# A change to a kernel

A Trainium2 kernel in Tile. Each change is traced through the code before it is run; then its result is given, and at the end why.

## The inputs

From the reference program:

~~~python
kernel_name = 'mk_adaln_d1_jaxref_r4_bd4b18'
~~~

The reference program's inputs, by name, type and shape:

~~~text
L0_attn_x: float32 [8, 1024, 256]
L0_attn_A: float32 [256, 256]
L0_attn_B: float32 [256, 256]
L0_attn_C: float32 [256, 256]
L0_attn_gamma: float32 [256]
L0_attn_beta: float32 [256]
L0_ffn_wf: float32 [256, 256]
L0_ffn_uf: float32 [256, 256]
L0_ffn_bf: float32 [256]
L0_ffn_wi: float32 [256, 256]
L0_ffn_ui: float32 [256, 256]
L0_ffn_bi: float32 [256]
L0_ffn_wc: float32 [256, 256]
L0_ffn_uc: float32 [256, 256]
L0_ffn_bc: float32 [256]
L0_ffn_wo: float32 [256, 256]
L0_ffn_uo: float32 [256, 256]
L0_ffn_bo: float32 [256]
L0_ffn_in_c: float32 [256]
L0_c: float32 [8, 256]
L0_wmod: float32 [256, 1536]
~~~

## The kernel

This version passes the check below.

~~~python
from collections import deque
from contextlib import ExitStack
import concourse.bass as bass
import concourse.tile as tile
from concourse import mybir
from concourse.masks import make_identity
from concourse._compat import with_exitstack
F32 = mybir.dt.float32
I32 = mybir.dt.int32
AF = mybir.ActivationFunctionType
ALU = mybir.AluOpType
AX = mybir.AxisListType
PSUM = bass.MemoryType.PSUM
DRAM = bass.MemoryType.DRAM
P = 128
NB = 8
S = 1024
D = 256
KC = D // P
J = 16
L = S // J
WARM = 52
UNIT = 8
GROUP = 16
NGROUP = L // GROUP
TOL = 2.0 ** -20
EPS = 1e-5
IDLE = 3
FLOOR = 0.25
W32 = 32
Q = P // W32
@with_exitstack
def adaln_kernel(
    ctx: ExitStack,
    tc: tile.TileContext,
    x: bass.AP,
    A: bass.AP,
    B: bass.AP,
    C: bass.AP,
    gamma: bass.AP,
    beta: bass.AP,
    wf: bass.AP,
    uf: bass.AP,
    bf: bass.AP,
    wi: bass.AP,
    ui: bass.AP,
    bi: bass.AP,
    wc: bass.AP,
    uc: bass.AP,
    bc: bass.AP,
    wo: bass.AP,
    uo: bass.AP,
    bo: bass.AP,
    in_c: bass.AP,
    c: bass.AP,
    wmod: bass.AP,
    out: bass.AP,
):
    nc = tc.nc
    ctx.enter_context(tc.manual_schedule())
    const = ctx.enter_context(tc.tile_pool(name="const", bufs=1))
    big = ctx.enter_context(tc.tile_pool(name="big", bufs=1))
    ld = ctx.enter_context(tc.tile_pool(name="ld", bufs=6))
    late = ctx.enter_context(tc.tile_pool(name="late", bufs=1))
    gates_p = ctx.enter_context(tc.tile_pool(name="gates_p", bufs=5))
    cpool = ctx.enter_context(tc.tile_pool(name="cpool", bufs=2))
    small = ctx.enter_context(tc.tile_pool(name="small", bufs=3))
    dram = ctx.enter_context(tc.tile_pool(name="dram", bufs=1, space=DRAM))
    psum = ctx.enter_context(tc.tile_pool(name="psum", bufs=3, space=PSUM))
    def bank(shape, name, tag="mm"):
        n = 1
        for v in shape[1:]:
            n *= v
        t = psum.tile([P, 512], F32, tag=tag, name=name, bufs=2 if tag == "rec" else 3)[: shape[0], :n]
        if len(shape) == 3:
            t = t.rearrange("p (a b) -> p a b", a=shape[1])
        return t
    def rec_bank(wide=False):
        return bank([P, KC, NB * J], "rec", "mm" if wide else "rec")
    def load_tile(name):
        return ld.tile([P, 2, D], F32, tag="ld", name=name)
    T = big.tile([P, KC, NB, L * J], F32, name="T")
    H = big.tile([P, KC, NB, L * J], F32, name="H")
    E = big.tile([P, KC, NB, J + 1], F32, name="E")
    def at_step(s):
        return slice(s * J, (s + 1) * J)
    idle = gates_p.tile([P, 2, D], F32, tag="gate", name="idle")
    nc.vector.memset(idle[:, 0, :], 0.0)
    idle_ps = bank([P, D], "idle_ps", "rec")
    def idle_mm():
        nc.tensor.matmul(idle_ps, idle[:, 0, :P], idle[:, 0, :], start=True, stop=True)
    for _ in range(IDLE):
        idle_mm()
    ident = const.tile([P, P], F32, name="ident")
    make_identity(nc, ident)
    mhalf = const.tile([P, 4], F32, name="mhalf")
    nc.gpsimd.memset(mhalf, -0.5)
    ones = const.tile([P, 1], F32, name="ones")
    nc.gpsimd.memset(ones, 1.0)
    nc.gpsimd.memset(E, 0.0)
    wT = {n: const.tile([P, KC, D], F32, name=f"{n}T") for n in
          ("A", "B", "C", "wf", "uf", "wi", "ui", "wc", "uc", "wo", "uo")}
    bias = {n: const.tile([P, KC], F32, name=f"{n}_col") for n in ("bf", "bi", "bc", "in_c")}
    first = {n: const.tile([P, KC], F32, name=f"{n}_first") for n in ("bf", "bi", "bc")}
    bo_bc = const.tile([P, D], F32, name="bo_bc")
    mods = const.tile([P, 4, NB], F32, name="mods")
    gg = const.tile([P, NB, D], F32, name="gg")
    gbeta = const.tile([P, NB, D], F32, name="gbeta")
    gb = const.tile([P, NB, D], F32, name="gb")
    scT = const.tile([P, KC, NB], F32, name="scT")
    scR = const.tile([P, KC, P], F32, name="scR")
    rows = dram.tile([3, NB * D], F32, name="rows")
    h1_rows = dram.tile([NB, S, D], F32, name="h1_rows")
    h2_rows = dram.tile([NGROUP * NB, Q, P, 2 * D // Q], F32, name="h2_rows")
    def unit_rows(t, b, u):
        rows = t[b].rearrange("(j s) d -> j s d", j=J)[:, u * UNIT : (u + 1) * UNIT]
        return rows if u >= 2 * (NGROUP - 1) else rows.rearrange("j s d -> s j d")
    def by_step(t):
        return t.rearrange("b (j s) d -> (b j) s d", j=J)
    def x_place(u):
        spots = {2: (0, 2), 3: (0, 3), 4: (1, 3)}
        if u == 0:
            return [gates_p.tile([P, 2, D], F32, tag="gate", name="x0") for _ in range(4)]
        if u == 1:
            return [cpool.tile([P, 2, D], F32, tag="c", name="x1") for _ in range(2)]
        if u in spots:
            k, pair = spots[u]
            t = H[:, k, :, pair * 2 * P : (pair + 1) * 2 * P]
        else:
            t = {5: gg, 6: gbeta, 7: gb}[u]
        return [t[:, :4, :], t[:, 4:, :]]
    def load_mod(col, queue):
        w = load_tile(f"wm_{col}")
        queue.dma_start(w, wmod[:, col * D : (col + 1) * D].rearrange("(k p) j -> p k j", p=P))
        return w
    def load_weight(src, name, queue):
        w = load_tile(f"{name}_nat")
        queue.dma_start(w, src.rearrange("(o p) i -> p o i", p=P))
        return w
    def silu_c():
        pair = load_tile("c_sb")
        c_sb, sig = pair[:NB, 0, :], pair[:NB, 1, :]
        nc.scalar.dma_start(c_sb, c)
        return c_sb, sig
    def silu_t(c_sb, sig):
        nc.scalar.activation(sig, c_sb, AF.Sigmoid)
        nc.vector.tensor_tensor(sig, c_sb, sig, ALU.mult)
        ps = bank([P, KC, NB], "scT_ps")
        for k in range(KC):
            nc.tensor.transpose(ps[:, k, :], sig[:, k * P : (k + 1) * P], ident[:NB, :NB])
        idle_mm()
        nc.vector.tensor_copy(
            scR.rearrange("p k (b j) -> p k b j", b=NB),
            ps.unsqueeze(3).to_broadcast([P, KC, NB, J]),
        )
        nc.scalar.copy(scT, ps)
    def mod_rows(w, i):
        ps = bank([P, D], f"row_ps_{i}", "gate")
        for k in range(KC):
            nc.tensor.matmul(ps, scR[:, k, :], w[:, k, :], start=(k == 0), stop=(k == KC - 1))
        if i == 0:
            nc.scalar.copy(row_mod[:, 0, :], ps)
        else:
            nc.scalar.add(row_mod[:, 1, :], ps, 1.0)
    def mod_cols(w, i, j0):
        ps = bank([P, 2, NB], f"mod_ps_{i}", "gate")
        for o in range(KC):
            for k in range(KC):
                nc.tensor.matmul(
                    ps[:, o, :], w[:, k, o * P : (o + 1) * P], scT[:, k, :],
                    start=(k == 0), stop=(k == KC - 1),
                )
            if o == KC - 1:
                dst = mods[:, j0 + 2 * i : j0 + 2 * i + 2, :]
                if i == 0:
                    nc.scalar.copy(dst, ps)
                else:
                    nc.scalar.add(dst, ps, 1.0)
            yield 4
    def gate_rows(wa, wb, gm):
        ps = bank([NB, 2, D], "gate_ps", "gate")
        for g, w in enumerate((wa, wb)):
            for k in range(KC):
                nc.tensor.matmul(
                    ps[:, g, :], scT[:, k, :], w[:, k, :], start=(k == 0), stop=(k == KC - 1)
                )
        sgn, mag = load_tile("sgn")[:NB, :, :], load_tile("mag")[:NB, :, :]
        nc.vector.tensor_scalar(sgn, ps, 0.0, 2.0, ALU.is_ge, ALU.mult)
        nc.vector.tensor_scalar(sgn, sgn, -1.0, None, ALU.add)
        yield
        nc.vector.tensor_tensor(mag, sgn, ps, ALU.mult)
        yield
        nc.vector.scalar_tensor_tensor(mag, mag, FLOOR, sgn, ALU.max, ALU.mult)
        yield
        for i in range(2):
            nc.vector.tensor_tensor(sgn[:, i, :], mag[:, 0, :], gm[:, i, :], ALU.mult)
        for i, src in enumerate((sgn[:, 0, :], sgn[:, 1, :], mag[:, 1, :])):
            nc.sync.dma_start(rows[i].rearrange("(b d) -> b d", b=NB), src)
    def spread(i):
        dst = (gbeta, gg, gb)[i]
        nc.sync.dma_start(dst.rearrange("p b d -> p (b d)"), rows[(1, 0, 2)[i]].partition_broadcast(P))
    def transposed(name, w, tag, copy=None):
        ps = bank([P, KC, D], f"{name}_ps", tag)
        for k in range(KC):
            for o in range(KC):
                nc.tensor.transpose(
                    ps[:, k, o * P : (o + 1) * P], w[:, o, k * P : (k + 1) * P], ident
                )
            if k == KC - 1:
                (copy or nc.scalar.copy)(wT[name], ps)
            yield 2
    def whole(parts):
        for _ in parts:
            pass
    def first_bias():
        for n, w in (("bf", "uf"), ("bi", "ui"), ("bc", "uc")):
            ps = bank([P, KC], f"{n}_ps", "gate")
            for m in range(KC):
                for k in range(KC):
                    nc.tensor.matmul(
                        ps[:, m : m + 1], wT[w][:, k, m * P : (m + 1) * P],
                        bias["in_c"][:, k : k + 1], start=(k == 0), stop=(k == KC - 1),
                    )
            for m in range(KC):
                nc.scalar.activation(
                    first[n][:, m : m + 1], ps[:, m : m + 1], AF.Identity,
                    bias=bias[n][:, m : m + 1],
                )
            yield 8
    def stats(dst, src, tag):
        st = small.tile([P, 6], F32, tag=f"st{tag}", name=f"st{tag}")
        nc.vector.bn_stats(st, src)
        nc.vector.bn_aggr(dst, st)
    def rstd_of(mv, n, tag):
        v = small.tile([P, n], F32, tag=f"v{tag}", name=f"v{tag}")
        nc.vector.tensor_scalar(v, mv[:, :, 1], EPS, None, ALU.add)
        r = small.tile([P, n], F32, tag=f"r{tag}", name=f"r{tag}", bufs=6)
        nc.gpsimd.tensor_tensor(r, v, mhalf[:, :n], ALU.pow)
        return r
    class FirstNorm:
        def __init__(self, keep=False):
            self.keep, self.tiles, self.ends, self.known, self.tp = keep, [], {}, {}, {}
        def load(self, s0, t):
            n = t.shape[1]
            nc.sync.dma_start(t, by_step(x)[:, s0 : s0 + n, :])
            self.tiles += [(s0 + q, t[:, q, :]) for q in range(n)]
            if self.keep:
                self.ends[s0 + n - 1] = (s0, t)
        def load_unit(self, u, parts=None):
            for i, t in enumerate(x_place(u)):
                if parts is None or i in parts:
                    self.load(u * UNIT + i * t.shape[1], t)
        def measure(self, i):
            if i >= len(self.tiles):
                return
            n = 2 if i < UNIT else 4
            if i % n == 0:
                self.mv = small.tile([P, 4, 2], F32, tag="mv1", name="mv1", bufs=6)[:, :n, :]
            stats(self.mv[:, i % n, :], self.tiles[i][1], "1")
            if i % n == n - 1:
                r = rstd_of(self.mv, n, "1")
                for q in range(n):
                    self.known[i - i % n + q] = (self.mv[:, q, 0:1], r[:, q : q + 1])
        def shift(self, i):
            if i >= len(self.tiles):
                return
            row, (m, r) = self.tiles[i][1], self.known.pop(i)
            nc.vector.scalar_tensor_tensor(
                row, row, m, row_mod[:, 1, :], ALU.subtract, ALU.mult
            )
            nc.vector.scalar_tensor_tensor(row, row, r, row_mod[:, 0, :], ALU.mult, ALU.add)
            if self.tiles[i][0] in self.ends:
                s0, t = self.ends[self.tiles[i][0]]
                nc.sync.dma_start(by_step(h1_rows)[:, s0 : s0 + t.shape[1], :], t)
        def turn(self, i):
            if i >= len(self.tiles):
                return
            tp = self.tp[i] = bank([P, KC, P], "tp1", "gate")
            for k in range(KC):
                nc.tensor.transpose(
                    tp[:, k, :], self.tiles[i][1][:, k * P : (k + 1) * P], ident
                )
        def place(self, i):
            if i in self.tp:
                nc.scalar.copy(T[:, :, :, at_step(self.tiles[i][0])], split(self.tp.pop(i)))
    def seed_b(s, wide=False):
        ps = rec_bank(wide)
        for k in range(KC):
            for m in range(KC):
                nc.tensor.matmul(
                    ps[:, m, :], wT["B"][:, k, m * P : (m + 1) * P], T[:, k, :, at_step(s)],
                    start=(k == 0 and m == 0), stop=False, skip_group_check=True,
                )
        return ps
    def seed_h(s):
        ps = rec_bank()
        nc.scalar.copy(split(ps), H[:, :, :, at_step(s)])
        return ps
    def split(ps):
        return ps.rearrange("p k (b j) -> p k b j", b=NB)
    def keep_b(ps, s):
        nc.scalar.copy(H[:, :, :, at_step(s)], split(ps))
    def add_a(ps, src):
        for k in range(KC):
            for m in range(KC):
                nc.tensor.matmul(
                    ps[:, m, :], wT["A"][:, k, m * P : (m + 1) * P], src[:, k, :, :],
                    start=False, stop=(k == KC - 1), skip_group_check=True,
                )
    starts, ends = E[:, :, :, 0:J], E[:, :, :, 1 : J + 1]
    class Sweep:
        def __init__(self, keep, direct=0):
            self.keep, self.direct, self.src, self.ps = keep, direct, starts, {}
        def seed(self, s):
            if s < L and s not in self.ps:
                self.ps[s] = seed_b(s) if s < self.direct else seed_h(s)
        def step(self, s):
            ps = self.ps.pop(s)
            add_a(ps, self.src)
            self.seed(s + 1)
            if self.keep:
                dst = H[:, :, :, at_step(s)]
            elif s == L - 1:
                dst = ends
            else:
                dst = split(load_tile("h")[:, :, : NB * J])
            nc.scalar.activation(dst, split(ps), AF.Tanh)
            self.src = dst
    class Behind:
        def __init__(self):
            self.xt, self.py, self.r3, self.po, self.pre, self.o = {}, {}, {}, {}, {}, {}
            self.ct, self.ut, self.h1, self.turned = {}, {}, {}, {}
        def at(self, i):
            g, b = divmod(i, NB)
            return g, b, slice(g * 2 * P, (g + 1) * 2 * P)
        def load(self, i, halves=(0, 1), pool=None):
            g, b, _ = self.at(i)
            for name, to, src in (("xt", self.xt, x), ("h1", self.h1, h1_rows)):
                if i not in to:
                    if pool is None:
                        to[i] = load_tile(name)
                    else:
                        to[i] = pool.tile([P, 2, D], F32, tag="gate", name=name)
                for q in halves:
                    nc.sync.dma_start(to[i][:, q, :], unit_rows(src, b, 2 * g + q))
        def add_beta(self, i):
            g, b, _ = self.at(i)
            nc.gpsimd.tensor_tensor(
                self.xt[i], self.xt[i],
                gbeta[:, b, :].unsqueeze(1).to_broadcast([P, 2, D]), ALU.add,
            )
        def reorder(self, i):
            g, b, cols = self.at(i)
            if g < NGROUP - 1:
                return
            for k in range(KC):
                nc.gpsimd.tensor_copy(
                    T[:, k, b, cols].rearrange("p (q j s) -> p q j s", q=2, j=J),
                    H[:, k, b, cols].rearrange("p (q s j) -> p q j s", q=2, j=J),
                )
        def project(self, i, halves=(0, 1)):
            g, b, _ = self.at(i)
            h = T if g == NGROUP - 1 else H
            py = bank([P, len(halves), D], "py")
            self.py[i, halves] = py
            for n, q in enumerate(halves):
                cq = slice((2 * g + q) * P, (2 * g + q + 1) * P)
                for k in range(KC):
                    nc.tensor.matmul(
                        py[:, n, :], h[:, k, b, cq], wT["C"][:, k, :],
                        start=(k == 0), stop=(k == KC - 1),
                    )
        def norms(self, i, halves=(0, 1), aside=()):
            g, b, cols = self.at(i)
            py, xt, h1 = self.py.pop((i, halves)), self.xt[i], self.h1[i]
            n = len(halves)
            nc.vector.tensor_tensor(py, py, h1[:, halves[0] : halves[0] + n, :], ALU.add)
            mv = small.tile([P, 2, 2], F32, tag="mv2", name="mv2")[:, :n, :]
            for m in range(n):
                stats(mv[:, m, :], py[:, m, :], "2")
            r = rstd_of(mv, n, "2")
            for m, q in enumerate(halves):
                nc.vector.scalar_tensor_tensor(
                    T[:, q, b, cols], py[:, m, :], mv[:, m, 0:1], gg[:, b, :],
                    ALU.subtract, ALU.mult,
                )
            mv3 = small.tile([P, 2, 2], F32, tag="mv3", name="mv3")[:, :n, :]
            for m, q in enumerate(halves):
                row = xt[:, q, :] if halves == (0,) else H[:, q, b, cols]
                nc.vector.scalar_tensor_tensor(
                    row, T[:, q, b, cols], r[:, m : m + 1], xt[:, q, :], ALU.mult, ALU.add
                )
                stats(mv3[:, m, :], row, "3")
            r3 = rstd_of(mv3, n, "3")
            for t in aside:
                self.second_turn(t)
            nmr = small.tile([P, 2], F32, tag="nmr", name="nmr", bufs=6)[:, :n]
            for m, q in enumerate(halves):
                nc.vector.tensor_scalar(
                    nmr[:, m : m + 1], mv3[:, m, 0:1], r3[:, m : m + 1], -1.0, ALU.mult, ALU.mult
                )
                self.r3[i, q] = (nmr[:, m : m + 1], r3[:, m : m + 1])
        def second_rows(self, i):
            g, b, cols = self.at(i)
            row = gates_p.tile([P, 2 * D], F32, tag="gate", name="row")
            for q in range(2):
                nmr, r3 = self.r3.pop((i, q))
                nc.scalar.activation(
                    row.rearrange("p (a q k f) -> p q k a f", a=Q, q=2, k=KC)[:, q],
                    H[:, q, b, cols].rearrange("p (k a f) -> p k a f", k=KC, a=Q),
                    AF.Identity, bias=nmr, scale=r3,
                )
            nc.sync.dma_start(
                h2_rows[i].rearrange("a p e -> p a e"), row.rearrange("p (a e) -> p a e", a=Q)
            )
        def second_back(self, i):
            g, b, cols = self.at(i)
            nc.sync.dma_start(
                T[:, :, b, cols],
                h2_rows[i].rearrange("a (m t) e -> (a m) (t e)", t=Q)
                .rearrange("p (c e) -> p c e", c=KC),
            )
        def second_turn(self, i):
            g, b, cols = self.at(i)
            turned = self.turned[i] = gates_p.tile([P, KC, 2 * P], F32, tag="gate", name="turned")
            pieces = T[:, :, b, cols].rearrange("p c (t q k f) -> p k c t q f", t=2, q=2, k=KC)
            for k in range(KC):
                nc.vector.transpose(
                    turned[:, k, :].rearrange("p (q m c t) -> p c t q m", q=2, m=W32, c=2),
                    pieces[:, k],
                )
        def second(self, i):
            g, b, cols = self.at(i)
            turned = self.turned.pop(i)
            for k in range(KC):
                nc.scalar.activation(
                    T[:, k, b, cols], turned[:, k, :], AF.Identity,
                    bias=mods[:, k, b : b + 1], scale=mods[:, 2 + k, b : b + 1],
                )
        names = (("i", "wi", "ui", "bi", AF.Sigmoid), ("g", "wc", "uc", "bc", AF.Tanh),
                 ("f", "wf", "uf", "bf", AF.Sigmoid))
        def gates_x(self, i, which):
            g, b, cols = self.at(i)
            for n, w, u, bs, func in (self.names[q] for q in which):
                pre = self.pre[i, n] = bank([P, KC, 2 * P], f"p{n}", "gate")
                for m in range(KC):
                    for k in range(KC):
                        nc.tensor.matmul(
                            pre[:, m, :], wT[w][:, k, m * P : (m + 1) * P], T[:, k, b, cols],
                            start=(m == 0 and k == 0), stop=(b == 0 and k == KC - 1),
                            skip_group_check=True,
                        )
        def gates_c(self, i):
            g, b, cols = self.at(i)
            if b == 0:
                self.ct[g] = cpool.tile([P, KC, 2 * P], F32, tag="c", name="ct")
            ct, act = self.ct[g], {}
            for n, w, u, bs, func in self.names:
                pre = self.pre.pop((i, n))
                if b > 0:
                    for m in range(KC):
                        for k in range(KC):
                            nc.tensor.matmul(
                                pre[:, m, :], wT[u][:, k, m * P : (m + 1) * P], ct[:, k, :],
                                start=False, stop=True, skip_group_check=True,
                            )
                act[n] = gates_p.tile([P, KC, 2 * P], F32, tag="gate", name=f"g{n}")
                col = (first if b == 0 else bias)[bs]
                for m in range(KC):
                    nc.scalar.activation(
                        act[n][:, m, :], pre[:, m, :], func, bias=col[:, m : m + 1]
                    )
            nc.gpsimd.tensor_tensor(act["i"], act["i"], act["g"], ALU.mult)
            if b == 0:
                for m in range(KC):
                    nc.vector.scalar_tensor_tensor(
                        ct[:, m, :], act["f"][:, m, :], bias["in_c"][:, m : m + 1],
                        act["i"][:, m, :], ALU.mult, ALU.add,
                    )
            else:
                nc.vector.tensor_tensor(act["f"], act["f"], ct, ALU.mult)
                nc.vector.tensor_tensor(ct, act["f"], act["i"], ALU.add)
        def last_c(self, g):
            ct = self.ct.pop(g)
            pu = bank([P, 2, D], "pu")
            for q in range(2):
                for k in range(KC):
                    nc.tensor.matmul(
                        pu[:, q, :], ct[:, k, q * P : (q + 1) * P], wT["uo"][:, k, :],
                        start=(k == 0), stop=(k == KC - 1),
                    )
            ut = self.ut[g] = late.tile([P, 2, D], F32, tag="ut", name="ut")
            nc.vector.tensor_tensor(ut, pu, bo_bc.unsqueeze(1).to_broadcast([P, 2, D]), ALU.add)
        def out_mm(self, i, tag="mm", split=False):
            g, b, cols = self.at(i)
            po = self.po[i] = []
            for q in range(2):
                cq = slice((2 * g + q) * P, (2 * g + q + 1) * P)
                if q == 0 or split:
                    new = bank([P, 2, D], "po", tag)
                po.append(new)
                for k in range(KC):
                    nc.tensor.matmul(
                        new[:, q, :], T[:, k, b, cq], wT["wo"][:, k, :],
                        start=(k == 0), stop=(k == KC - 1),
                    )
        def out_add(self, i):
            g, b, cols = self.at(i)
            o = self.o[i] = load_tile("o")
            nc.vector.tensor_tensor(o, self.po.pop(i)[0], self.ut[g], ALU.add)
            nc.scalar.activation(o, o, AF.Tanh)
        def out_tail(self, i):
            g, b, cols = self.at(i)
            o = self.o.pop(i)
            row = gb[:, b, :].unsqueeze(1).to_broadcast([P, 2, D])
            nc.vector.tensor_tensor(o, o, row, ALU.mult)
            nc.gpsimd.tensor_tensor(H[:, :, b, cols], H[:, :, b, cols], o, ALU.add)
            for q in range(2):
                self.store(i, q, nc.sync)
        def store(self, i, q, queue):
            g, b, cols = self.at(i)
            queue.dma_start(unit_rows(out, b, 2 * g + q), H[:, q, b, cols])
        def last_add(self, i):
            g, po = self.at(i)[0], self.po[i]
            for q in (slice(0, 1), slice(1, 2)) if i == NGROUP * NB - 1 else (slice(0, 2),):
                part, more = po[q.start][:, q, :], self.ut[g][:, q, :]
                nc.vector.tensor_tensor(part, part, more, ALU.add)
                nc.scalar.activation(part, part, AF.Tanh)
        def last_mul(self, i):
            g, b, cols = self.at(i)
            po, row = self.po.pop(i), gb[:, b, :].unsqueeze(1)
            if i < NGROUP * NB - 1:
                o = load_tile("o")
                nc.vector.tensor_tensor(o, po[0], row.to_broadcast([P, 2, D]), ALU.mult)
                nc.gpsimd.tensor_tensor(H[:, :, b, cols], H[:, :, b, cols], o, ALU.add)
                self.store(i, 0, nc.sync)
                return
            for q in range(2):
                half = po[q][:, q, :]
                nc.vector.tensor_tensor(half, half, row[:, 0, :], ALU.mult)
                nc.vector.tensor_tensor(H[:, q, b, cols], H[:, q, b, cols], half, ALU.add)
                self.store(i, q, nc.scalar)
        def finish(self, i0, ready):
            n = NGROUP * NB
            tags = ("gate", "rec", "mm")
            for i in range(i0 + 1, n):
                self.out_mm(i, tags[(i - i0) % 3], i == n - 1)
            ready()
            for i in range(i0, n + 1):
                if i < n - 1:
                    self.last_add(i)
                if i > i0 + 1 and i < n - 1:
                    self.store(i - 2, 1, nc.scalar)
                if i > i0:
                    self.last_mul(i - 1)
                if i == n - 1:
                    self.last_add(i)
                    self.store(i - 2, 1, nc.scalar)
                    self.store(i - 1, 1, nc.sync)
        def run(self, sweep=None, make=None, compare=None, ready=lambda: None):
            n = NGROUP * NB
            lag = 3
            steps = deque(range(GROUP, L)) if sweep is not None else ()
            checks = []
            def step():
                if steps:
                    s = steps.popleft()
                    sweep.step(s)
                    if s == L - 1:
                        checks.append(compare())
            def have(i):
                return 0 <= i < n
            if sweep is None:
                self.load(0)
                self.add_beta(0)
            for t in range(n + lag):
                j, o = t - lag, t - lag - NB
                for check in checks:
                    next(check, None)
                later = have(t + 1) and (sweep is None or t + 1 >= lag)
                if have(t - 1):
                    self.second_rows(t - 1)
                if later:
                    self.load(t + 1)
                if have(t - 1):
                    self.second_back(t - 1)
                if have(j):
                    self.gates_c(j)
                if later:
                    self.reorder(t + 1)
                early = sweep is not None and t < lag
                if not early:
                    if have(t):
                        self.project(t)
                    step()
                else:
                    step()
                    self.project(t, (1,))
                    nc.gpsimd.tensor_copy(H[:, 0, self.at(t)[1], self.at(t)[2]], self.xt[t][:, 0, :])
                    self.norms(t, (1,))
                    step()
                    make(6 if t < lag - 1 else 99)
                    if have(j + 1):
                        self.gates_x(j + 1, (0,))
                    step()
                    make(6)
                    if have(j + 1):
                        self.gates_x(j + 1, (1,))
                    step()
                    if have(t - 1):
                        self.second_turn(t - 1)
                        self.second(t - 1)
                    make(4)
                if have(j + 1):
                    self.gates_x(j + 1, (2,) if early else (0, 1, 2))
                turn = [t - 1] if have(t - 1) and not early else []
                if have(t) and not early:
                    self.norms(t, aside=turn)
                for i in turn:
                    if not have(t):
                        self.second_turn(i)
                    self.second(i)
                if have(o):
                    self.out_mm(o)
                    self.out_add(o)
                if j == n - 1:
                    self.out_mm(o + 1, "gate")
                if have(j) and j % NB == NB - 1:
                    self.last_c(j // NB)
                if have(o - 1):
                    self.out_tail(o - 1)
                if j == n - 1:
                    self.out_tail(o)
                    self.finish(o + 1, ready)
                if later:
                    self.add_beta(t + 1)
                if not early:
                    step()
    c_sb, sig = silu_c()
    norm = FirstNorm(True)
    xs = [gates_p.tile([P, 2, D], F32, tag="gate", name="xs") for _ in range(2)]
    wm = [load_mod(0, nc.sync), load_mod(1, nc.scalar)]
    norm.load(L - WARM, xs[0])
    nat = {"B": load_weight(B, "B", nc.sync)}
    norm.load(L - WARM + 2, xs[1])
    nat["A"] = load_weight(A, "A", nc.sync)
    nat["C"] = load_weight(C, "C", nc.sync)
    for half, more in enumerate(((("wi", wi), ("wc", wc)), (("wf", wf), ("ui", ui), ("uc", uc)))):
        norm.load_unit(2, (half,))
        for n, w in more:
            nat[n] = load_weight(w, n, nc.sync)
    for u in range(3, UNIT):
        norm.load_unit(u)
    silu_t(c_sb, sig)
    row_mod = late.tile([P, 2, D], F32, tag="ut", name="row_mod")
    def between(*names):
        for n in names:
            whole(transposed(n, nat[n], "rec"))
    for i in range(2):
        norm.measure(i)
    for i in range(2):
        mod_rows(wm[i], i)
    for n in ("B", "A"):
        whole(transposed(n, nat[n], "mm"))
    for i in range(2):
        norm.shift(i)
        norm.measure(2 + i)
        norm.turn(i)
        if i == 0:
            between("C")
        norm.place(i)
    def gate_tables():
        wa, wb = load_mod(2, nc.sync), load_mod(5, nc.sync)
        gm = load_tile("gm")[:NB, :, :]
        nc.sync.dma_start(gm[:, 0, :], gamma.partition_broadcast(NB))
        nc.sync.dma_start(gm[:, 1, :], beta.partition_broadcast(NB))
        nc.sync.dma_start(bo_bc, bo.partition_broadcast(P))
        for n, v in (("bf", bf), ("bi", bi), ("bc", bc), ("in_c", in_c)):
            nc.sync.dma_start(bias[n], v.rearrange("(k p) -> p k", p=P))
        yield
        yield
        for _ in gate_rows(wa, wb, gm):
            yield
    def weights():
        todo = [(3, None), (4, None), ("uf", uf), (None, None), ("wo", wo), ("uo", uo)]
        ahead = deque()
        def fetch():
            while todo and len(ahead) < 4:
                n, w = todo.pop(0)
                if n is None:
                    ahead.append((n, None))
                elif w is None:
                    ahead.append((n, load_mod(n, nc.sync)))
                else:
                    ahead.append((n, load_weight(w, n, nc.sync)))
        fetch()
        yield 0
        while ahead:
            n, w = ahead.popleft()
            if n is None:
                parts = first_bias()
            elif n in (3, 4):
                parts = mod_cols(w, n - 3, 0)
            else:
                parts = transposed(n, w, "gate")
            yield from parts
            fetch()
    def make(records):
        while records > 0:
            n = next(made, None)
            if n is None:
                return
            records -= n
    tables, made = gate_tables(), weights()
    def ahead(i):
        norm.shift(i + 4)
        norm.measure(i + 8)
    ps = {}
    for i in range(2):
        s = L - WARM + i
        ps[s] = seed_b(s, True)
        if i == 0:
            src = H[:, :, :, at_step(0)]
            nc.scalar.activation(src, split(ps[s]), AF.Tanh)
        if i == 1:
            norm.place(2)
        keep_b(ps[s], s)
        between(*(("wi", "wc"), ("wf", "ui", "uc"))[i])
        norm.shift(i + 2)
        norm.measure(2 * i + 4)
        norm.measure(2 * i + 5)
        if i == 0:
            norm.turn(2)
    sweep = Sweep(True, direct=L - WARM)
    for s in range(L - WARM, L):
        m = s - (L - WARM)
        cur = ps.pop(s)
        if m == 2 * UNIT:
            norm.load_unit(0)
            norm.load_unit(1)
        if m > 0:
            add_a(cur, src)
            src = ends if s == L - 1 else H[:, :, :, at_step(s % (L - WARM))]
            nc.scalar.activation(src, split(cur), AF.Tanh)
        norm.turn(m + 3)
        norm.place(m + 3)
        ahead(m)
        if s + 2 < L:
            ps[s + 2] = seed_b(s + 2, True)
            keep_b(ps[s + 2], s + 2)
        else:
            sweep.seed(s + 2 - L)
        if s >= 33 and s % 3 == 0:
            next(tables, None)
    for _ in tables:
        pass
    behind = Behind()
    for s in range(GROUP):
        sweep.step(s)
        norm.turn(WARM + 3 + s)
        norm.place(WARM + 3 + s)
        ahead(WARM + s)
        if s == 0:
            next(made)
        if s == 1:
            for i in range(3):
                spread(i)
        if s == 5:
            for i in range(2):
                behind.load(i, (0,), gates_p)
        if s == UNIT:
            for i in range(2):
                behind.load(i, (1,))
                behind.add_beta(i)
            behind.load(2)
            behind.add_beta(2)
        if s in (10, 12, 14):
            behind.project((s - 10) // 2, (0,))
            behind.norms((s - 10) // 2, (0,))
        elif s >= L - WARM:
            make(6)
    flag = const.tile([1, 1], I32, name="flag")
    def compare():
        diff, near = load_tile("diff"), load_tile("near")
        diff, near = (
            t.rearrange("p k d -> p (k d)")[:, : KC * NB * J].rearrange("p (a j) -> p a j", j=J)
            for t in (diff, near)
        )
        nc.vector.tensor_tensor(
            diff, H[:, :, :, at_step(L - 1)].rearrange("p k b j -> p (k b) j"),
            E[:, :, :, 1:].rearrange("p k b j -> p (k b) j"), ALU.subtract,
        )
        nc.vector.tensor_scalar(near, diff, TOL, None, ALU.is_le)
        nc.vector.scalar_tensor_tensor(near, diff, -TOL, near, ALU.is_ge, ALU.mult)
        count = small.tile([P, 1], F32, tag="count", name="count")
        nc.vector.tensor_reduce(count, near, AX.XY, ALU.add)
        yield
        total = bank([1, 1], "total")
        nc.tensor.matmul(total, count, ones, start=True, stop=True)
        nc.vector.tensor_scalar(flag, total, float(P * KC * NB * J), None, ALU.not_equal)
    again = []
    def ready():
        again.append(nc.values_load(flag[0:1, 0:1], min_val=0, max_val=1))
        engines = [mybir.EngineType[n] for n in ("PE", "Activation", "DVE", "Pool", "SP")]
        tc.mark_branch_hint_location("again", "LikelyTaken", engines)
    behind.run(sweep, make, compare, ready)
    with tc.If(again[0] == 0, preferred_fallthrough_block=False, label="again") as once:
        pass
    with once.Else():
        row_mod = late.tile([P, 2, D], F32, tag="ut", name="row_mod")
        for i in range(2):
            mod_rows(load_mod(i, nc.sync), i)
        for u in range(L // UNIT):
            redo = FirstNorm()
            for q in range(0, UNIT, 2):
                redo.load(u * UNIT + q, load_tile("xs"))
            for i in range(UNIT):
                redo.measure(i)
            for i in range(UNIT):
                redo.shift(i)
                redo.turn(i)
                redo.place(i)
            for s in range(u * UNIT, (u + 1) * UNIT):
                keep_b(seed_b(s), s)
        for keep in (False, True):
            with tc.For_i(0, 1 if keep else J - 1, 1):
                again_sweep = Sweep(keep)
                again_sweep.seed(0)
                for s in range(L):
                    again_sweep.step(s)
        Behind().run()
_INS = ['L0_attn_x', 'L0_attn_A', 'L0_attn_B', 'L0_attn_C', 'L0_attn_gamma', 'L0_attn_beta',
        'L0_ffn_wf', 'L0_ffn_uf', 'L0_ffn_bf', 'L0_ffn_wi', 'L0_ffn_ui', 'L0_ffn_bi',
        'L0_ffn_wc', 'L0_ffn_uc', 'L0_ffn_bc', 'L0_ffn_wo', 'L0_ffn_uo', 'L0_ffn_bo',
        'L0_ffn_in_c', 'L0_c', 'L0_wmod']
_OUTS = [((NB, S, D), 'float32')]
def kernel(**inputs):
    import numpy as _np
    import concourse.bacc as _bacc
    import concourse.tile as _tile
    from concourse import mybir as _mybir
    from concourse.bass_utils import run_bass_kernel_spmd as _run
    nc = _bacc.Bacc("TRN2", target_bir_lowering=False, num_devices=1)
    arrays, args = {}, []
    for name in _INS:
        a = _np.ascontiguousarray(inputs[name])
        arrays[f"in_{name}_dram"] = a
        args.append(nc.dram_tensor(f"in_{name}_dram", a.shape, _mybir.dt.from_np(a.dtype), kind="ExternalInput").ap())
    for i, (shape, dtype) in enumerate(_OUTS):
        dt = _mybir.dt.from_np(_np.dtype(dtype))
        args.append(nc.dram_tensor(f"out_{i}_dram", shape, dt, kind="ExternalOutput").ap())
    with _tile.TileContext(nc) as tc:
        adaln_kernel(tc, *args)
    r = _run(nc, [arrays], core_ids=[0])
    got = tuple(r.results[0][f"out_{i}_dram"] for i in range(len(_OUTS)))
    return got[0]
~~~

## The check

Each version is built for the chip and then run in the instruction-level simulator with its race detector on. The run must end, and the outputs must be finite and agree with the reference within bounds. A version can fail by a data race, a semaphore race, a deadlock, NaN or inf, wrong values, a read of memory that it has not written, or a refusal by the build. The simulator fills memory that was never written with NaN and refuses most reads of bytes that still belong to an earlier tile. Tile gives a tile its slot at its first write; tiles of one tag take their slots in the order in which the code first writes them, while other ready work may be reordered; a deadlock over slots is found when the kernel is built.

## Change 1, to the kernel above

~~~diff
--- before.py
+++ after.py
@@ -413,6 +413,24 @@
             nc.sync.dma_start(
                 h2_rows[i].rearrange("a p e -> p a e"), row.rearrange("p (a e) -> p a e", a=Q)
             )
+        def near_rows(self, i):
+            g, b, cols = self.at(i)
+            for q in range(2):
+                nmr, r3 = self.r3.pop((i, q))
+                nc.scalar.activation(
+                    T[:, q, b, cols], H[:, q, b, cols], AF.Identity, bias=nmr, scale=r3
+                )
+        def near(self, i):
+            g, b, cols = self.at(i)
+            tp = bank([P, KC, 2 * P], "tp2")
+            for q in range(2):
+                for k in range(KC):
+                    nc.tensor.transpose(
+                        tp[:, k, q * P : (q + 1) * P],
+                        T[:, q, b, g * 2 * P + k * P : g * 2 * P + (k + 1) * P], ident,
+                    )
+            self.turned[i] = tp
+            self.second(i)
         def second_back(self, i):
             g, b, cols = self.at(i)
             nc.sync.dma_start(
@@ -570,56 +588,67 @@
                         checks.append(compare())
             def have(i):
                 return 0 <= i < n
+            def whole_norms(i):
+                self.project(i, (1,))
+                g, b, cols = self.at(i)
+                nc.gpsimd.tensor_copy(H[:, 0, b, cols], self.xt[i][:, 0, :])
+                self.norms(i, (1,))
+            def fill():
+                for i in range(2):
+                    step()
+                    whole_norms(i)
+                self.load(3)
+                step()
+                make(8)
+                step()
+                self.near_rows(0)
+                make(8)
+                step()
+                self.near(0)
+                self.project(2)
+                self.norms(2)
+                self.gates_x(0, (0,))
+                step()
+                self.near_rows(1)
+                self.gates_x(0, (1,))
+                step()
+                self.near(1)
+                self.gates_x(0, (2,))
+                self.add_beta(3)
+                step()
+                make(99)
             if sweep is None:
                 self.load(0)
                 self.add_beta(0)
-            for t in range(n + lag):
+            else:
+                fill()
+            for t in range(0 if sweep is None else lag, n + lag):
                 j, o = t - lag, t - lag - NB
                 for check in checks:
                     next(check, None)
-                later = have(t + 1) and (sweep is None or t + 1 >= lag)
-                if have(t - 1):
+                later = have(t + 1)
+                far = have(t - 1)
+                if far:
                     self.second_rows(t - 1)
                 if later:
                     self.load(t + 1)
-                if have(t - 1):
+                if far:
                     self.second_back(t - 1)
                 if have(j):
                     self.gates_c(j)
                 if later:
                     self.reorder(t + 1)
-                early = sweep is not None and t < lag
-                if not early:
-                    if have(t):
-                        self.project(t)
-                    step()
-                else:
-                    step()
-                    self.project(t, (1,))
-                    nc.gpsimd.tensor_copy(H[:, 0, self.at(t)[1], self.at(t)[2]], self.xt[t][:, 0, :])
-                    self.norms(t, (1,))
-                    step()
-                    make(6 if t < lag - 1 else 99)
-                    if have(j + 1):
-                        self.gates_x(j + 1, (0,))
-                    step()
-                    make(6)
-                    if have(j + 1):
-                        self.gates_x(j + 1, (1,))
-                    step()
-                    if have(t - 1):
-                        self.second_turn(t - 1)
-                        self.second(t - 1)
-                    make(4)
+                if have(t):
+                    self.project(t)
+                step()
                 if have(j + 1):
-                    self.gates_x(j + 1, (2,) if early else (0, 1, 2))
-                turn = [t - 1] if have(t - 1) and not early else []
-                if have(t) and not early:
-                    self.norms(t, aside=turn)
-                for i in turn:
-                    if not have(t):
-                        self.second_turn(i)
-                    self.second(i)
+                    self.gates_x(j + 1, (0, 1, 2))
+                if have(t):
+                    self.norms(t, aside=[t - 1] if far else [])
+                elif far:
+                    self.second_turn(t - 1)
+                if far:
+                    self.second(t - 1)
                 if have(o):
                     self.out_mm(o)
                     self.out_add(o)
@@ -634,8 +663,7 @@
                     self.finish(o + 1, ready)
                 if later:
                     self.add_beta(t + 1)
-                if not early:
-                    step()
+                step()
     c_sb, sig = silu_c()
     norm = FirstNorm(True)
     xs = [gates_p.tile([P, 2, D], F32, tag="gate", name="xs") for _ in range(2)]
@@ -682,7 +710,7 @@
         for _ in gate_rows(wa, wb, gm):
             yield
     def weights():
-        todo = [(3, None), (4, None), ("uf", uf), (None, None), ("wo", wo), ("uo", uo)]
+        todo = [("uf", uf), (3, None), (4, None), (None, None), ("wo", wo), ("uo", uo)]
         ahead = deque()
         def fetch():
             while todo and len(ahead) < 4:
@@ -771,14 +799,15 @@
         if s == UNIT:
             for i in range(2):
                 behind.load(i, (1,))
-                behind.add_beta(i)
+            behind.add_beta(0)
             behind.load(2)
-            behind.add_beta(2)
-        if s in (10, 12, 14):
-            behind.project((s - 10) // 2, (0,))
-            behind.norms((s - 10) // 2, (0,))
-        elif s >= L - WARM:
-            make(6)
+        if s in (10, 12):
+            i = (s - 10) // 2
+            behind.project(i, (0,))
+            behind.norms(i, (0,))
+            behind.add_beta(i + 1)
+        elif s > 10:
+            make(8 if s > 11 else 4)
     flag = const.tile([1, 1], I32, name="flag")
     def compare():
         diff, near = load_tile("diff"), load_tile("near")
~~~

### Trace

1. The hunks, in order.
 - New `near_rows(i)`: two ACT activations from H to `T[:, q, b, cols]`, popping `r3`. New `near(i)`: an "mm" bank `tp2`, four PE transposes of T, then `second(i)` reading PSUM.
 - `run`: the early branch (t = 0..2) becomes `fill()`. It touches tags "mm", "rec", "gate" and "ld", among others, and takes 8 sweep steps instead of 12. The loop then starts at t = 3.
 - `weights`: `todo` now begins with "uf", ahead of 3 and 4.
 - The GROUP loop: `add_beta` calls are spread out, the half norms run only for i = 0, 1, and `make` gets new budgets (4 at s=11, 8 at s=13..15).

2. `near_rows` and `near`: are the rows complete and the operands legal? `norms(0,(0,))` leaves its row in `xt[0][:,0,:]`, and `whole_norms` copies that into `H[:, 0, b, cols]`. `norms(0,(1,))` writes `H[:, 1, b, cols]`. Both `r3` keys exist when `near_rows(0)` runs. Each transpose takes 128 tokens by 128 features and writes feature-major into `tp[:, k, q*P:...]`. The tile is 2*256 = 512 fp32 per partition, one bank. The Trainium skill's PSUM page lets ScalarE read PSUM, so `second` reading `tp` is legal. `second` overwrites T only after all four transposes have read it, because it depends on `tp`. This closes.

3. Is beta added once per tile, and before use? At s=8 `add_beta(0)` runs. At s=10 `norms(0,(0,))` is followed by `add_beta(1)`, and at s=12 `norms(1,(0,))` by `add_beta(2)`. `add_beta(3)` is in `fill`, after `self.load(3)`, and `norms(3)` follows at t = 3. At t = 3, `later` loads tile 4 and adds its beta. Each tile gets it once.

4. Does the half norm at s=10 destroy T that a seed still needs? `norms(0,(0,))` writes `T[:, 0, 0, 0:256]`, steps 0..15. `sweep.step(10)` has already issued `seed_b(11)`, the last direct seed since `direct=12`. Closed by `self.seed(s + 1)` preceding it.

5. Do the sweep steps keep ahead of `project`? `fill` takes steps 16..23, and each t from 3 takes two. Before t = 8: 24 + 10 = 34, with 32 needed. Before t = 16: 24 + 26 = 50, with 48 needed. The `reorder(24)` at t = 23 needs 64: 24 + 40 = 64 after t = 22. `compare()` is appended at t = 22. Its first part runs at the start of t = 23, before `norms(24)` overwrites H, and its second part at t = 24. Closes.

6. The `made` generator, counted by hand. `next(made)` at s=0 fetches uf, 3, 4, None and yields 0.
 - s=11, `make(4)`: uf transposed, 2+2.
 - s=13, `make(8)`: wo fetched, then mod 3, 4+4.
 - s=14, `make(8)`: uo fetched, then mod 4, 4+4.
 - s=15, `make(8)`: `first_bias` "bf", 8.
 - `fill`, first `make(8)`: "bi". Second `make(8)`: "bc".
 That spends 4+24+16 = 44, exactly uf 4 + mods 16 + biases 24. Left over for `make(99)` are wo (4) and uo (4). `mods` and `wT["uf"]` are ready before their readers.

7. "ld" slots, 6. At the start of `fill`, xt2, h1 2, wo and uo are live. `load(3)` adds two, making six. `norms(2)` frees two before `load(4)`, and wo/uo would be freed by their transposes. No excess here.

8. "mm" slots, 3: py0, py1, tp2(0), py2, tp2(1). Each has its last reader (norms on DVE, or `second` on ACT) written in `fill` before the third tile after it needs a slot. No cycle.

9. "gate" PSUM slots, 3 by `bufs=2 if tag == "rec" else 3`. In `fill`:
 - `self.gates_x(0, (0,))` takes slot 1 for `pre[0,"i"]`.
 - `self.gates_x(0, (1,))` takes slot 2 for `pre[0,"g"]`.
 - `self.gates_x(0, (2,))` takes slot 3 for `pre[0,"f"]`.
 Who releases them? Only `gates_c(0)`, through `pre = self.pre.pop((i, n))` and its ACT activations. It is called at t = 3, after `fill` returns.

10. What lies between? `step()` uses "rec", and then `make(99)` runs. By step 6 this reaches `parts = transposed(n, w, "gate")` for wo, whose `bank([P, KC, D], ..., "gate")` asks for a fourth gate bank at its first PE transpose. That transpose waits for a `pre` tile to be released. The release needs the ACT activations of `gates_c(0)`. On ACT the written order is `nc.scalar.copy(wT["wo"], ps)`, the uo copy, `second_rows(2)`, then `gates_c(0)`. The wo copy waits for the wo transposes, so ACT never gets to `gates_c(0)`. The cycle is: PE transpose waits for slot, slot waits for ACT activation, ACT activation waits behind the copy, copy waits for PE transpose.

11. Could reordering rescue it? `gates_c(0)` has b = 0, so it needs no PE matmul and does not depend on wo. A scheduler free to hoist it could escape. The kernel enters `tc.manual_schedule()`, whose name points to the written order, and the Trainium skill's PSUM page describes the ScalarE queue as strict FIFO. In the version before, `make(6 if t < lag - 1 else 99)` at t = 2 drained wo and uo before `gates_x(0, (0,))` took any gate bank, so this situation did not arise.

12. Could one "gate" slot be spare? The banks total 3 mm + 2 rec + 3 gate = 8, all of PSUM, and tags do not share slots. None is spare.

13. Weighing: data flow, beta, sweep lead, "ld" and "mm" all close. The one fault is the fourth "gate" tile in `make(99)` while three `pre` tiles are held until `gates_c(0)`. In written order it is certain and arises while slots are assigned, before any value is computed. The forecast is a deadlock over PSUM slots, found at build.

Verdict before the run: it deadlocks (chance of passing: 4 in 100).

### Result

The version deadlocked.

~~~text
DeadlockException: Deadlock detected!
Tile wo_ps_1980 (needed by I-1981, InstMatmult from kernel.py::206) is waiting for a slot of tag 'gate' of pool 'psum' (bufs=3); all of that tag's slots are held by pf_1967, pg_1948, pi_1934.
If the tiles on a line above must be live at the same time, raise bufs= for their tag or give some of them another tag.
  line 881, in kernel: with _tile.TileContext(nc) as tc:
~~~

## Trying a fix

Steps 9 and 10 found it: `wo_ps_1980` is their fourth bank of tag 'gate' (bufs=3), and `pf_1967`, `pg_1948`, `pi_1934` are the three `pre` tiles held for `gates_c(0)`. The drain must precede `self.gates_x(0, (0,))`, with the biases already made.

~~~diff
--- before.py
+++ after.py
@@ -608,4 +608,5 @@
                 self.project(2)
                 self.norms(2)
+                make(99)
                 self.gates_x(0, (0,))
                 step()
@@ -617,5 +618,4 @@
                 self.add_beta(3)
                 step()
-                make(99)
             if sweep is None:
                 self.load(0)
~~~

At the new place only wo and uo are left, and no `pre` tile exists, so their two gate banks are freed by their ACT copies. The three `pre` tiles then fit until `gates_c(0)`. The ld count peaks at six after `load(3)`, and both weights leave before `load(4)`. The two mm tiles around it are read by work already written. The remaining risk is a fault of the new `near` path that the build deadlock hid. Chance of passing: 86 in 100.

The patched version passed the check.

The run confirms that the patched version builds and passes; it was not run on a chip. The patch cures the fault: every preparation stays, and wo and uo return their banks before a `pre` tile exists. It gives up drawing those transposes after sweep steps 21 to 23. By the code, `make(99)` in place of the second `make(8)` in `fill` would also serve, untested. The `near` path passed with it. The word "must" in the try is too strict: by the code, a drain placed after `self.gates_x(0, (0,))` but before `self.gates_x(0, (2,))` still finds at least one gate bank free, and wo and uo can use that bank in turn. The biases need not be made before the drain either, as, by the code, `make(99)` in place of the second `make(8)` in `fill`, which also makes "bc", shows.

## Why change 1 failed

The deciding rule comes from the build's message: a tile gets no slot of its tag while all of that tag's slots are held. Here the holders' last readers, the activations of `gates_c(0)`, stand behind the copy that needs the new tile.

In the kernel before the change, the two `make(6)` calls at t = 1 used up wo and uo, one iteration before `gates_x(0, (0,))` took a bank at t = 2. The `make(99)` at t = 2 found nothing left.

On a chip. The build stops while the instructions are being ordered, so no program exists and nothing reaches a chip.

The trace in hindsight. Steps 9 and 10 decided it, and the message bears out the tag, the count of 3 and who holds the slots.

One sentence of step 11 is false: in the version before, it was not the `make(99)` at t = 2 that drained wo and uo. There s=13 and s=15 take the two `mod_cols`, t = 0 takes uf and the three biases, and the two `make(6)` calls at t = 1 take wo and uo. Its conclusion, that no `pre` tile was held when they asked for a bank, stands.

Step 11 rested partly on a guess, reading the name `tc.manual_schedule()` as keeping the written order. The result settles that `gates_c(0)` was not hoisted to free a slot. The patched version's pass also supports the closures in steps 2 to 8, whose lines it leaves unchanged apart from the place of `make(99)`. No second fault showed.

To carry over. When a change regroups work around a generator that allocates from a shared PSUM tag, count its units to see which tiles remain at each call. Then check that tiles held until a later function, plus the one requested, fit that tag's `bufs`.
